# A change to a kernel

A Trainium2 kernel in raw Bass. Each change is traced through the code before it is run; then its result is given, and at the end why.

## The inputs

The reference program's inputs, by name, type and shape:

~~~text
x: float32 [16, 256, 256]
ctx_768: float32 [16, 77, 192]
mask_BxS2_bk0: bool [16, 77]
mask_BxS_bf1: bool [16, 256]
mask_BxS2_bf1: bool [16, 77]
L0_attn_W: float32 [256, 256]
L0_xattn_W_q: float32 [256, 512]
L0_xattn_W_k: float32 [192, 512]
L0_xattn_W_v: float32 [192, 512]
L0_xattn_W_o: float32 [512, 256]
L0_xattn_b_o: float32 [256]
L0_ffn_router_w: float32 [256, 8]
L0_ffn_router_b: float32 [8]
L0_ffn_W1: float32 [8, 256, 1024]
L0_ffn_b1: float32 [8, 1024]
L0_ffn_W2: float32 [8, 1024, 256]
L0_ffn_b2: float32 [8, 256]
L1_attn_ln1_g: float32 [256]
L1_attn_ln1_b: float32 [256]
L1_attn_ln2_g: float32 [256]
L1_attn_ln2_b: float32 [256]
L1_attn_time_mix_k: float32 [256]
L1_attn_time_mix_v: float32 [256]
L1_attn_time_mix_r: float32 [256]
L1_attn_time_decay: float32 [256]
L1_attn_time_first: float32 [256]
L1_attn_Wk: float32 [256, 256]
L1_attn_Wv: float32 [256, 256]
L1_attn_Wr: float32 [256, 256]
L1_attn_Wo: float32 [256, 256]
L1_attn_cmix_k: float32 [256]
L1_attn_cmix_r: float32 [256]
L1_attn_Wck: float32 [1024, 256]
L1_attn_Wcv: float32 [256, 1024]
L1_attn_Wcr: float32 [256, 256]
L1_xattn_Wq: float32 [256, 128]
L1_xattn_Wk: float32 [192, 128]
L1_xattn_Wv: float32 [192, 256]
L1_xattn_W_film_in: float32 [256, 512]
L1_xattn_b_film_in: float32 [512]
L1_xattn_W_film_out: float32 [256, 512]
L1_xattn_b_film_out: float32 [512]
L1_xattn_g_norm_in: float32 [256]
L1_xattn_b_norm_in: float32 [256]
L1_xattn_g_norm_out: float32 [256]
L1_xattn_b_norm_out: float32 [256]
L1_xattn_g_ffn: float32 [256]
L1_xattn_b_ffn: float32 [256]
L1_xattn_W1: float32 [256, 1024]
L1_xattn_b1: float32 [1024]
L1_xattn_W2: float32 [1024, 256]
L1_xattn_b2: float32 [256]
L1_xattn_log_dt: float32 [256]
L1_xattn_A_re: float32 [256, 64]
L1_xattn_A_im: float32 [256, 64]
L1_xattn_C_re: float32 [256, 64]
L1_xattn_C_im: float32 [256, 64]
L1_xattn_D_skip: float32 [256]
L1_xattn_mod_gate: float32 []
L1_ffn_weights: float32 [256, 256]
L1_ffn_scale: float32 [256]
L1_ffn_bias: float32 [256]
~~~

## The kernel

This version passes the check below. Parts that the changes do not touch are left out, as marked.

~~~python
from contextlib import ExitStack
import numpy as np
import concourse.bass as bass
from concourse import mybir
F32 = mybir.dt.float32
I32 = mybir.dt.int32
U32 = mybir.dt.uint32
U8 = mybir.dt.uint8
ALU = mybir.AluOpType
ACT = mybir.ActivationFunctionType
AX = mybir.AxisListType
P = 128
B, S, D = 16, 256, 256
KD = D // P
NT = B * S // P
# ... lines 16 to 51 left out
        last = nc.vector.bn_stats(st[:, t, :], x)
# ... lines 53 to 56 left out
        last = nc.vector.bn_aggr(mv[:, t, :], st[:, t, :])
# ... lines 58 to 69 left out
def attention_and_router(nc, args, X, k, hot, xs_dram, chunks, cxT, cxU, sent, scattered):
    WINDOW, KEYS = 64, 192
    J, C, H, DH, E = 77, 192, 8, 64, 8
    INNER = H * DH
    MB = INNER // P
    PAIRS = B // 2
    with ExitStack() as ctx:
        def sb(name, shape, dt=F32):
            return ctx.enter_context(nc.sbuf_tensor("A_" + name, shape, dt))
        def ps(name, shape):
            return ctx.enter_context(nc.psum_tensor("A_" + name, shape, F32))
        W, band = sb("W", [P, KD, D]), sb("band", [P, 2, KEYS])
        Wq, Wo, bo = sb("Wq", [P, KD, INNER]), sb("Wo", [P, MB, D]), sb("bo", [P, D])
# ... lines 83 to 89 stand in the diff
        stB, mvB, varB, rstdB = sb("stB", [P, 2, 6]), sb("mvB", [P, 2, 2]), sb("varB", [P, 2]), sb("rstdB", [P, 2])
        nmB, nmrB = sb("nmB", [P, 2]), sb("nmrB", [P, 2])
        stR, mvR, varR, rstdR = sb("stR", [P, 2, 6]), sb("mvR", [P, 2, 2]), sb("varR", [P, 2]), sb("rstdR", [P, 2])
        hA, hTA, qTA = sb("hA", [P, 2, 2, D]), sb("hTA", [P, KD, S]), sb("qTA", [P, KD, S])
        scA, prA, prTA = sb("scA", [P, 2, KEYS]), sb("prA", [P, 2, S]), sb("prTA", [P, 2, S])
        mxA, nmxA, smA, rsA = sb("mxA", [P, 2]), sb("nmxA", [P, 2]), sb("smA", [P, 2]), sb("rsA", [P, 2])
        ra = sb("ra", [P, 2, D])
        hB, hTB, qTB = sb("hB", [P, 2, D]), sb("hTB", [P, KD, S]), sb("qTB", [P, MB, S])
        scB, prB, prTB = sb("scB", [P, 2, H, J]), sb("prB", [P, 2, H, J]), sb("prTB", [J, H, 2, P])
# ... lines 99 to 101 left out
        top, at, atf = sb("top", [P, 2, 8]), sb("at", [P, 2, 8], U32), sb("atf", [P, NT])
        tri, picked, target = sb("tri", [P, P]), sb("picked", [P, NT, E]), sb("target", [P, NT], I32)
        ones, seen, rank = sent["ones"], sent["seen"], sent["rank"]
        p_turn, p_qo = ps("pturn", [P, 2, 256]), ps("pqo", [P, 2, 256])
        p_A = ps("pA", [P, 2, 256])
        p_qa = ps("pqa", [P, 2, 512])
        p_s = ps("ps", [P, 2, 512])
        p_out = ps("pout", [P, 512])
        p_context = (p_qa[:, 0, :], p_qa[:, 1, :], p_s[:, 0, :], p_s[:, 1, :], p_out[:],
                     p_turn[:].rearrange("p a b -> p (a b)"))
        a, b, r, ld, xl = groups(
            nc, ctx, ("A", "stats aggr var rstd h xh hTp hT qp qT scp sc nmx pr prTp prT op rs ra x"),
# ... lines 114 to 120 stand in the diff
            return X[:, 2 * i:2 * i + 2, :]
        def rank_place(i):
            return p_turn[:, 0, 2 * E:4 * E] if i < B - 2 else p_qo[:, 0, 0:2 * E]
        def context_slot(n):
            return p_context[n % len(p_context)]
        @block.sync
        def _(sp):
            def load_x(n):
                first, count = chunks[n]
                sp.dma_start(X[:, 2 * first:2 * (first + count), :],
# ... lines 131 to 140 stand in the diff
            load_x(1)
            sp.dma_start(Wq[:], args["L0_xattn_W_q"].rearrange("(k p) n -> p k n", p=P)).then_inc(ld["wq"], 16)
            sp.dma_start(Wv[:, 0, :], args["L0_xattn_W_v"][0:P]).then_inc(ld["wv"], 16)
            for half in range(2):
                sp.dma_start(Wv[64 * half:64 * half + 64, 1, :], args["L0_xattn_W_v"][P:C]).then_inc(ld["wv"], 16)
            sp.dma_start(mask[:], args["mask_BxS2_bk0"].rearrange("b j -> (b j)").partition_broadcast(P)).then_inc(ld["mask"], 16)
            load_x(2)
            sp.dma_start(Wo[:], args["L0_xattn_W_o"].rearrange("(k p) n -> p k n", p=P)).then_inc(ld["wo"], 16)
            sp.dma_start(bo[:], args["L0_xattn_b_o"].partition_broadcast(P)).then_inc(ld["wo"], 16)
            for n in range(3, len(chunks)):
                load_x(n)
            sp.dma_start(rw[:], args["L0_ffn_router_w"].rearrange("(k p) e -> p k e", p=P)).then_inc(ld["rw"], 16)
            sp.dma_start(rb[:], args["L0_ffn_router_b"].partition_broadcast(P)).then_inc(ld["rw"], 16)
            for e in range(E):
                sp.dma_start(xs_dram[e * B * S:(e + 1) * B * S].rearrange("(p b) d -> p (b d)", p=P)
                             .rearrange("p (c z) -> p c z", z=P),
                             k["zero"][:].unsqueeze(1).to_broadcast([P, B * S * D // P // P, P])).then_inc(ld["zeroed"], 16)
            sp.wait_ge(ld["zeroed"], 16 * E)
        @block.gpsimd
        def _(pool):
            nc.gpsimd.memset(band[:], 0.0).then_inc(ld["band"], 1)
            nc.gpsimd.memset(prA[:], 0.0).then_inc(ld["band"], 1)
            pool.wait_ge(ld["band"], 2)
            nc.gpsimd.affine_select(out=band[:], in_=band[:], compare_op=ALU.is_ge, fill=-1e9, base=WINDOW,
                                    pattern=[[64, 2], [-1, KEYS]], channel_multiplier=1).then_inc(ld["band"], 1)
            pool.wait_ge(ld["band"], 3)
            nc.gpsimd.affine_select(out=band[:], in_=band[:], compare_op=ALU.is_ge, fill=-1e9, base=WINDOW,
                                    pattern=[[-64, 2], [1, KEYS]], channel_multiplier=-1).then_inc(ld["band"], 1)
            nc.gpsimd.iota(number[:], [[1, E]], base=0, channel_multiplier=0,
                           allow_small_or_imprecise_dtypes=True).then_inc(ld["number"], 1)
            nc.gpsimd.memset(seen[:, 0, :], 0.0).then_inc(ld["ones"], 1)
            nc.gpsimd.memset(ones[:], 1.0).then_inc(ld["ones"], 1)
            pool.wait_ge(ld["ones"], 2)
            nc.gpsimd.affine_select(out=tri[:], in_=ones[:], compare_op=ALU.is_gt, fill=0.0, base=0,
                                    pattern=[[1, P]], channel_multiplier=-1).then_inc(ld["tri"], 1)
# ... lines 176 to 190 left out
            def scatter(i):
                pool.wait_ge(r["target"], i + 1)
                if i == 0:
                    pool.wait_ge(ld["zeroed"], 16 * E)
# ... lines 195 to 199 left out
            for n in range(B + 5):
                if n + 1 < B:
                    rstd(a, mvA, varA, rstdA, n + 1)
                if n == 1:
                    pool.wait_ge(ld["wo"], 32)
# ... lines 205 to 214 left out
        def _(dve):
# ... lines 216 to 235 left out
            def apply_A(i):
                past(dve, a["op"], i - 2)
                past(dve, a["xh"], i - 2)
                apply(a, mvA, rstdA, x_of(i), hA[:, i % 2], i)
            def add_h(i):
                dve.wait_ge(a["h"], i + 1)
                ve.tensor_tensor(x_of(i), x_of(i), hA[:, i % 2], ALU.add).then_inc(a["xh"], 1)
            def masked(i):
                dve.wait_ge(a["scp"], i + 1)
                past(dve, a["pr"], i - 1)
                for t in range(2):
                    last = ve.tensor_tensor_reduce(scA[:, t, :], p_A[:, t, 0:KEYS], band[:, t, :], 1.0, LOWEST,
                                                   ALU.add, ALU.max, mxA[:, t:t + 1])
                last.then_inc(a["sc"], 1)
                dve.wait_ge(a["sc"], i + 1)
                ve.tensor_scalar(nmxA[:], mxA[:], -1.0, None, ALU.mult).then_inc(a["nmx"], 1)
# ... lines 252 to 263 left out
            def scores(i, t):
                dve.wait_ge(b[f"s{t}"], i + 1)
                past(dve, b[f"e{t}"], i - 1)
                mb = bias[:, i:i + 1, :].to_broadcast([P, 4, J])
                for g in range(2):
                    last = ve.tensor_tensor(scB[:, t].rearrange("p (m g) j -> p g m j", g=2)[:, g],
                                            p_s[:, g, 0:4 * J].rearrange("p (h j) -> p h j", h=4), mb, ALU.add)
# ... lines 271 to 274 left out
                ve.tensor_tensor(scB[:, t], scB[:, t], mxB[:, t, :].unsqueeze(2).to_broadcast([P, H, J]),
                                 ALU.subtract).then_inc(b[f"sub{t}"], 1)
            def probs(i, t):
# ... lines 278 to 282 left out
                ve.tensor_tensor(prB[:, t], prB[:, t], rsB[:, t, :].unsqueeze(2).to_broadcast([P, H, J]),
# ... lines 284 to 294 left out
            def choose(i):
# ... lines 296 to 309 left out
                for t in range(2):
                    last = ve.tensor_scalar(hot[:, 2 * i + t, :], number[:], atf[:, 2 * i + t:2 * i + t + 1], None,
                                            ALU.is_equal)
                last.then_inc(r["hot"], 1)
            def count(i):
                dve.wait_ge(r["hot"], i + 1)
                if i == 0:
                    dve.wait_ge(ld["ones"], 2)
# ... lines 318 to 326 left out
                                                   1.0, 0.0, ALU.mult, ALU.add, rank[:, 2 * i + t:2 * i + t + 1])
                last.then_inc(r["rk"], 1)
                dve.wait_ge(r["rk"], i + 1)
                ve.scalar_tensor_tensor(out=target[:, 2 * i:2 * i + 2], in0=atf[:, 2 * i:2 * i + 2], scalar=float(B * S),
                                        in1=rank[:, 2 * i:2 * i + 2], op0=ALU.mult, op1=ALU.add).then_inc(r["target"], 1)
            def keep_keys(first, last):
                for n in range(first, last):
                    c, parity, m = n // 8, n // 4 % 2, n % 4
                    dve.wait_ge(ld["kp"], n + 1)
                    ve.tensor_copy(kT[:, m, parity, 4 * c:4 * c + 4, :],
# ... lines 337 to 342 stand in the diff
                if n == 0:
                    keep_keys(0, 6)
                if i + 1 < B:
                    stats_A(i + 1)
                if i < B:
                    add_h(i)
                if i + 1 < B:
                    apply_A(i + 1)
                if n == 0:
                    keep_keys(6, 10)
                if i < B:
                    masked(i)
                if n == 0:
                    keep_keys(10, 16)
                    dve.wait_ge(ld["mask"], 16)
                    ve.tensor_scalar(bias[:].rearrange("p b j -> p (b j)"), mask[:], 1.0, -LOWEST,
                                     ALU.subtract, ALU.mult).then_inc(ld["bias"], 1)
                    dve.wait_ge(ld["bias"], 1)
                if 0 <= n - 4 < B - 2:
                    count(n - 4)
                if n == B + 2:
                    number_rows(B - 2)
                if 0 <= j < B:
# ... lines 366 to 378 left out
                if 0 <= n - 3 < B:
                    if n == 3:
                        dve.wait_ge(ld["rw"], 32)
                        dve.wait_ge(ld["number"], 1)
# ... lines 383 to 390 left out
        def _(act):
            ac = nc.scalar
            def keep_context(n):
                act.wait_ge(ld["cxTp"], n + 1)
                to = cxT[:, n // 2, 4 * (n % 2):4 * (n % 2) + 4, :] if n < 4 else cxU[:, 4 * (n - 4):4 * (n - 4) + 4, :]
                ac.activation(to, context_slot(n)[:, 0:4 * J].rearrange("p (i j) -> p i j", i=4), ACT.Copy).then_inc(ld["cxT"], 1)
            def turned(s, h, i):
                act.wait_ge(s["hTp"], i + 1)
                ac.activation(h[0], h[1], ACT.Copy).then_inc(s["hT"], 1)
            def queries(i, half):
                act.wait_ge(b[("q01", "q23")[half]], i + 1)
                ac.activation(qTB[:, 2 * half:2 * half + 2, :], p_qa[:, half, :].rearrange("p (m q) -> p m q", m=2),
                              ACT.Copy, scale=float(DH) ** -0.5).then_inc(b[("qT01", "qT23")[half]], 1)
            def queries_A(i):
                act.wait_ge(a["qp"], i + 1)
                ac.activation(qTA[:], p_qo[:], ACT.Copy).then_inc(a["qT"], 1)
            def exps_A(i):
                act.wait_ge(a["nmx"], i + 1)
                act.wait_ge(ld["band"], 4)
                past(act, a["prTp"], i - 1)
                past(act, a["rs"], i - 1)
                for t in range(2):
                    last = ac.activation(prA[:, t, 64 * t:64 * t + KEYS], scA[:, t, :], ACT.Exp, bias=nmxA[:, t:t + 1],
                                         accum_out=smA[:, t:t + 1])
                last.then_inc(a["pr"], 1)
            def values(i):
                act.wait_ge(b["v"], i // 2 + 1)
                for parity, bank in ((0, p_out[0:J, :]), (1, p_turn[0:J].rearrange("p a b -> p (a b)"))):
                    ac.activation(v[:, parity, :], bank, ACT.Copy).then_inc(b["vcopy"], 1)
            def turned_probs_A(i):
                act.wait_ge(a["prTp"], i + 1)
                ac.activation(prTA[:], p_A[:], ACT.Copy).then_inc(a["prT"], 1)
            def apply_B(i):
                act.wait_ge(b["nmr"], i + 1)
                past(act, b["hTp"], i - 1)
                for t in range(2):
                    last = ac.activation(hB[:, t, :], x_of(i)[:, t, :], ACT.Identity, bias=nmrB[:, t:t + 1],
                                         scale=rstdB[:, t:t + 1])
                last.then_inc(b["h"], 1)
            def exps_B(i, t):
                act.wait_ge(b[f"sub{t}"], i + 1)
                past(act, b[f"T{t}"], i - 1)
                ac.activation(prB[:, t], scB[:, t], ACT.Exp).then_inc(b[f"e{t}"], 1)
            def attended(i):
# ... lines 435 to 437 left out
                for t in range(2):
                    last = ac.activation(ra[:, t, :], p_qo[:, t, :], ACT.Relu, scale=rsA[:, t:t + 1])
                last.then_inc(a["ra"], 1)
            def turned_probs_B(i, t):
                act.wait_ge(b[f"T{t}"], i + 1)
                src = p_qa if t == 0 else p_s
                ac.activation(prTB[:, :, t, :], src[0:J].rearrange("j a (c q) -> j (a c) q", q=P),
                              ACT.Copy).then_inc(b[f"prT{t}"], 1)
            def outputs(i):
                act.wait_ge(b["av"], i + 1)
                past(act, b["op"], i - 1)
                for half in range(2):
# ... lines 450 to 455 stand in the diff
                i, j = n, n - 1
                if i < B:
                    turned(a, (hTA[:], p_A[:]), i)
                if 0 <= j < B:
                    queries(j, 0)
                if i < B:
                    queries_A(i)
                if 0 <= j < B:
                    queries(j, 1)
                if i < B:
                    exps_A(i)
                if 0 <= j < B and j % 2 == 0:
                    values(j)
                if 0 <= n - 3 < B:
                    turned(r, (hTR[:], p_turn[:]), n - 3)
                if i < B:
                    turned_probs_A(i)
                if 0 <= j < B:
# ... lines 474 to 483 left out
                    outputs(j)
                if i < B:
                    turned(b, (hTB[:], p_turn[:]), i)
        @block.tensor
        def _(pe):
            te = nc.tensor
            def turn(out, h):
                for t in range(2):
                    for kb in range(KD):
# ... lines 493 to 504 stand in the diff
                    last.then_inc(ld["cxTp"], 1)
            def keys(first, last_n):
                def out(n):
                    return context_slot(n)[:, 0:4 * J].rearrange("p (i j) -> p i j", i=4)
                for pair in range(first, last_n, 2):
                    for n in (pair, pair + 1):
                        c, parity, m = n // 8, n // 4 % 2, n % 4
                        if n < 6:
                            pe.wait_ge(ld["cxT"], 8)
                        else:
                            pe.wait_ge(ld["kT"], n - 5)
                        te.matmul(out(n), Wk[:, 0, m * P:(m + 1) * P], cxT[:, parity, 4 * c:4 * c + 4, :], start=True,
                                  stop=False)
                    for n in (pair, pair + 1):
                        c, parity, m = n // 8, n // 4 % 2, n % 4
                        rows = slice(64 * (n % 2), 64 * (n % 2) + 64)
                        te.matmul(out(n), Wk[rows, 1, m * P:(m + 1) * P], cxU[rows, 8 * c + parity:8 * c + 8:2, :],
                                  start=False, stop=True).then_inc(ld["kp"], 1)
            def turn_A(i):
                pe.wait_ge(a["h"], i + 1)
                past(pe, a["prT"], i - 1)
                turn(p_A, hA[:, i % 2]).then_inc(a["hTp"], 1)
            def queries(i, half):
                pe.wait_ge(b["hT"], i + 1)
                past(pe, b["aT"], i - 1)
                for m in (2 * half, 2 * half + 1):
                    for kb in range(KD):
                        last = te.matmul(p_qa[:, half, (m % 2) * S:(m % 2 + 1) * S], Wq[:, kb, m * P:(m + 1) * P],
                                         hTB[:, kb, :], start=kb == 0, stop=kb == KD - 1)
                last.then_inc(b[("q01", "q23")[half]], 1)
            def queries_A(i):
                pe.wait_ge(a["hT"], i + 1)
                past(pe, a["ra"], i - 1)
                for e in range(KD):
                    for kb in range(KD):
                        last = te.matmul(p_qo[:, e, :], W[:, kb, e * P:(e + 1) * P], hTA[:, kb, :],
                                         start=kb == 0, stop=kb == KD - 1)
                last.then_inc(a["qp"], 1)
            def scores_A(i):
                pe.wait_ge(a["qT"], i + 1)
                for t in range(2):
                    for e in range(KD):
                        last = te.matmul(p_A[:, t, 0:KEYS], qTA[:, e, t * P:(t + 1) * P],
                                         hTA[:, e, 64 * t:64 * t + KEYS], start=e == 0, stop=e == KD - 1)
                last.then_inc(a["scp"], 1)
            def values(i):
# ... lines 551 to 553 left out
                banks = (p_out[0:J, :], p_turn[0:J].rearrange("p a b -> p (a b)"))
                for parity in range(2):
                    te.matmul(banks[parity], cxT[:, parity, i // 2, :], Wv[:, 0, :], start=True, stop=False)
                for parity in range(2):
                    rows = slice(64 * parity, 64 * parity + 64)
                    last = te.matmul(banks[parity], cxU[rows, i + parity, :], Wv[rows, 1, :], start=False, stop=True)
                last.then_inc(b["v"], 1)
            def scores_B(i, t):
# ... lines 562 to 567 left out
                for hd in range(H):
                    rows = slice(DH * (hd % 2), DH * (hd % 2) + DH)
                    last = te.matmul(p_s[:, hd % 2, (hd // 2) * J:(hd // 2 + 1) * J],
                                     qTB[rows, hd // 2, t * P:(t + 1) * P], kT[rows, hd // 2, i % 2, i // 2, :],
# ... lines 572 to 575 left out
                past(pe, b["hT"], min(i + 2, B - 1))
                pe.wait_ge(b["vcopy"], 2 * min((i + 2) // 2 + 1, B // 2))
                turn(p_turn, hR).then_inc(r["hTp"], 1)
            def turn_probs_A(i):
                pe.wait_ge(a["pr"], i + 1)
                for t in range(2):
                    for kb in range(2):
                        last = te.transpose(p_A[:, kb, t * P:(t + 1) * P], prA[:, t, kb * P:(kb + 1) * P], k["ident"][:])
                last.then_inc(a["prTp"], 1)
            def attend_A(i):
# ... lines 586 to 594 stand in the diff
                pe.wait_ge(b["vcopy"], 2 * min((i + 1) // 2 + 1, B // 2))
                past(pe, b["x"], i - 1)
                for t in range(2):
                    for m in range(MB):
                        last = te.matmul(p_out[:, t * D:(t + 1) * D], aT[:, m, t * P:(t + 1) * P], Wo[:, m, :],
                                         start=m == 0, stop=m == MB - 1)
                last.then_inc(b["op"], 1)
            def turn_probs_B(i, t):
                pe.wait_ge(b[f"pr{t}"], i + 1)
                if t:
                    pe.wait_ge(b["sc1"], i + 1)
                dst = p_qa if t == 0 else p_s
                for hd in range(H):
                    last = te.transpose(dst[0:J, hd // 4, (hd % 4) * P:(hd % 4 + 1) * P], prB[:, t, hd, :], k["ident"][:])
                last.then_inc(b[f"T{t}"], 1)
            def logits(i):
                pe.wait_ge(r["hT"], i + 1)
                for t in range(2):
                    for kb in range(KD):
                        last = te.matmul(p_turn[:, 0, t * E:(t + 1) * E], hTR[:, kb, t * P:(t + 1) * P], rw[:, kb, :],
                                         start=kb == 0, stop=kb == KD - 1)
                last.then_inc(r["lgp"], 1)
            def ranks(i):
                pe.wait_ge(r["hT"], i + 1 if i == B - 2 else min(i + 2, B))
                pe.wait_ge(r["seen"], i + 1)
                pe.wait_ge(ld["tri"], 1)
                tiles = slice(2 * i, 2 * i + 2)
                to = rank_place(i)
                te.matmul(to, tri[:], hot[:, tiles, :].rearrange("p n e -> p (n e)"), start=True, stop=False)
                te.matmul(to, ones[:], seen[:, tiles, :].rearrange("p n e -> p (n e)"), start=False,
                          stop=True).then_inc(r["rkp"], 1)
            def head_outputs(i):
                for t in range(2):
                    pe.wait_ge(b[f"prT{t}"], i + 1)
                for hd in range(H):
                    last = te.matmul(p_qa[DH * (hd % 2):DH * (hd % 2) + DH, hd // 4, (hd // 2 % 2) * S:(hd // 2 % 2 + 1) * S],
                                     v[:, i % 2, hd * DH:(hd + 1) * DH], prTB[:, hd].rearrange("j t q -> j (t q)"),
                                     start=True, stop=True)
                last.then_inc(b["av"], 1)
            def turn_B(i):
                pe.wait_ge(b["h"], i + 1)
                past(pe, r["lg"], i - 3)
                past(pe, r["rk"], i - 4)
                turn(p_turn, hB).then_inc(b["hTp"], 1)
            turn_context()
            pe.wait_ge(ld["w"], 16)
            pe.wait_ge(ld["wk"], 48)
            for n in range(B + 4):
                i, j, q, c = n, n - 1, n - 2, n - 3
                if n == 1:
                    pe.wait_ge(ld["kT"], 16)
                    pe.wait_ge(ld["wq"], 16)
                    pe.wait_ge(ld["wv"], 48)
                    pe.wait_ge(ld["wo"], 32)
                if n == 3:
                    pe.wait_ge(ld["rw"], 32)
                if i < B:
                    turn_A(i)
                if n == 0:
                    keys(0, 6)
                if 0 <= j < B:
                    queries(j, 0)
                if i < B:
                    queries_A(i)
                if 0 <= j < B:
                    queries(j, 1)
                if n == 0:
                    keys(6, 10)
                if i < B:
                    scores_A(i)
                if n == 0:
                    keys(10, 16)
                if 0 <= j < B and j % 2 == 0:
                    values(j)
                if 0 <= j < B:
                    scores_B(j, 0)
                if n == B + 2:
                    ranks(B - 2)
                if 0 <= c < B:
                    turn_R(c)
                if i < B:
                    turn_probs_A(i)
                if 0 <= j < B:
                    scores_B(j, 1)
# ... lines 679 to 697 left out
def place_rows(nc, args, hot, place, owner, source, W1, W2, loaded, sent, E, BLOCKS):
    with ExitStack() as ctx:
        def sb(name, shape, dt=F32):
            return ctx.enter_context(nc.sbuf_tensor("R_" + name, shape, dt))
        tot, row = sb("tot", [P, E]), sb("row", [P, NT, E])
# ... lines 703 to 707 left out
        c = semaphores(nc, ctx, "Rc", "number counts step place owner")
# ... lines 709 to 713 left out
        def _(pool):
            nc.gpsimd.iota(number_b[:], [[1, BLOCKS], [0, E]], base=0, channel_multiplier=0,
                           allow_small_or_imprecise_dtypes=True).then_inc(c["number"], 1)
        @block.vector
        def _(dve):
# ... lines 719 to 730 left out
            step(nc.vector.tensor_tensor_scan(end[:], sent["ones"][:, 0:E], nb[:], 0.0, ALU.mult, ALU.add))
            dve.wait_ge(c["number"], 1)
# ... lines 733 to 749 left out
        def _(pe):
            nc.tensor.matmul(p_tot[:, 0:E], sent["ones"][:], sent["seen"][:, NT, :], start=True,
                             stop=True).then_inc(c["counts"], 1)
def expert_blocks(nc, args, k, owner, source, xs_dram, ys_dram, W1, W2, loaded, scattered, E, F, BLOCKS, X, y, ahead, lw, folded_film,
# ... lines 754 to 756 left out
    with ExitStack() as ctx:
        def sb(name, shape, dt=F32):
            return ctx.enter_context(nc.sbuf_tensor("F_" + name, shape, dt))
# ... lines 760 to 767 left out
        N, NA, NC, G4, Q4, GC, F2, C = 64, 32, 8, 32, 4, 8, 2 * D, 192
# ... lines 769 to 787 left out
        row = spare[0:1, 3840:4864]
# ... lines 789 to 806 left out
        def _(sp):
            def load_film():
                WvT_in = args["L1_xattn_Wv"].rearrange("(k p) c -> p k c", p=P)
                sp.dma_start(WvT[:, :, 0:C], WvT_in).then_inc(c["film"], 16)
                sp.dma_start(WvT[:, :, C:2 * P], WvT_in[:, :, P:C]).then_inc(c["film"], 16)
# ... lines 812 to 818 left out
            def load_kernel():
                for half in range(2):
                    rows = slice(N * half, N * half + N)
                    cols = slice(P * half, P * half + P)
                    for n in ("A_re", "A_im", "C_re", "C_im"):
                        sp.dma_start(m[n.replace("_", "")][rows, :], args["L1_xattn_" + n][:, cols]).then_inc(c["load"], 16)
                    sp.dma_start(m["ldt"][rows, :],
# ... lines 826 to 903 left out
        def _(dve):
# ... lines 905 to 919 left out
            def add_b1(i):
                dve.wait_ge(dma[f"b1{i % 2}"], 16 * (i // 2 + 1))
                for f in range(2):
                    dve.wait_ge(s[f"up{f}"], i + 1)
                    past(dve, s[f"uTp{f}"], i - 1)
                    cols = slice(512 * f, 512 * f + 512)
# ... lines 926 to 952 left out
                ve.tensor_tensor(row[:, 0:D], row[:, 0:D], g_in[0:1, :], ALU.mult).then_inc(c["row"], 1)
# ... lines 954 to 1002 left out
            def short_powers(part):
# ... lines 1004 to 1006 left out
                if part >= 2:
                    dve.wait_ge(c[f"kp{part - 2}"], 1)
# ... lines 1009 to 1019 left out
            def eighth_power(part):
                z = pw[part % 2]
                product(z[:, :, :, :, 5:9], z[:, :, :, :, 1:5], z[:, :, :, :, 4], 4)
                if part:
                    dve.wait_ge(c[f"kp{part - 1}"], 1)
# ... lines 1025 to 1034 left out
            def keep_kernel(part):
                dve.wait_ge(c[f"kp{part}"], 1)
# ... lines 1037 to 1103 left out
        def _(act):
# ... lines 1105 to 1121 left out
            def keep_film(kb):
                act.wait_ge(c["vf"], kb + 1)
                nc.scalar.activation(Wvf[:, kb, :].rearrange("p (a f) -> p a f", a=2), p_k2, ACT.Copy,
# ... lines 1125 to 1144 left out
        def _(pe):
# ... lines 1146 to 1188 left out
            def kernel(part):
# ... lines 1190 to 1193 left out
                for g in range(GC):
                    for half in range(2):
                        rows = slice(N * half, N * half + N)
                        for r in range(2):
                            last = nc.tensor.matmul(p_k[:, half, part % 2, g].rearrange("p q c -> p (q c)"),
                                                    gp[rows, r, g].rearrange("p q a -> p (q a)"),
                                                    pw[part % 2][rows, r, g, :, 0:NC], start=r == 0, stop=r == 1)
                last.then_inc(c[f"kp{part}"], 1)
# ... lines 1202 to 1233 left out
def mixing_and_state_space(nc, args, k, place, ys_dram, cxT, cxU, out, ahead, lw, folded_film, folded_row, spectrum_in):
    J, C, H, DH, DM = 77, 192, 4, 32, 4 * D
# ... lines 1236 to 1240 left out
    with ExitStack() as ctx:
        def sb(name, shape, dt=F32):
            return ctx.enter_context(nc.sbuf_tensor("E_" + name, shape, dt))
        def ps(name, shape):
            return ctx.enter_context(nc.psum_tensor("E_" + name, shape, F32))
        w = {"sign": sb("sign", [P, KD, D]), "scale": sb("scale", [P, D]), "Wvf": sb("Wvf", [P, 2, 4 * D]),
             "VW": sb("VW", [J + 1, 4 * D])}
# ... lines 1248 to 1255 left out
        vmask, vbias = ahead["vmask"], sb("vbias", [P, J])
# ... lines 1257 to 1277 left out
        xT, qkT, kTz, heads = sb("xT", [P, KD, S]), sb("qkT", [P, S + J]), sb("kTz", [P, H, J]), sb("heads", [P, H, J])
        sc, wk, ex = sb("sc", [P, 2, H, J]), sb("wk", [P, 2, H, J]), sb("ex", [P, 2, H, J])
        m8 = sb("m8", [P, 4, 2, H, 8])
        nmx, sm, rs = sb("nmx", [P, 2, H]), sb("sm", [P, 2, H]), sb("rs", [P, 2, H])
        am, amT = sb("am", [P, 2, J]), sb("amT", [J + 1, S])
# ... lines 1283 to 1288 left out
        row = {n: rowb[n][:].unsqueeze(1).to_broadcast([P, 2, D]) for n in ROWS}
        d = semaphores(nc, ctx, "D", "init cols ag1 rs1 rsD h n1 T1 mA mB mix kp vp rp diff val gate r4 r123 ppn ex "
                       "num den inv rw state op x1 ag2 rs2 n2 xx1")
# ... lines 1292 to 1302 left out
        def _(sp):
# ... lines 1304 to 1311 left out
            for half in range(2):
                sp.dma_start(Wk[64 * half:64 * half + 64, 1, :], args["L1_xattn_Wk"][P:C]).then_inc(lw["first"], 16)
# ... lines 1314 to 1320 left out
            for n in ROWS:
                sp.dma_start(rowb[n][:], args[n].partition_broadcast(P)).then_inc(lw["rows"], 16)
            load(w["sign"], "L1_ffn_weights", "rows")
            sp.dma_start(w["scale"][:], args["L1_ffn_scale"].partition_broadcast(P)).then_inc(lw["rows"], 16)
# ... lines 1325 to 1329 left out
        def _(pool):
# ... lines 1331 to 1409 left out
            g.memset(amT[64:J + 1, :], 1.0).then_inc(d["init"], 1)
# ... lines 1411 to 1443 left out
        def _(dve):
# ... lines 1445 to 1488 left out
            def difference(t):
                dve.wait_ge(d["kp"], t + 1)
# ... lines 1491 to 1513 left out
            def gated(t):
# ... lines 1515 to 1518 left out
                v.scalar_tensor_tensor(out=num[:], in0=gate[:], scalar=1.0, in1=num[:], op0=ALU.add,
                                       op1=ALU.mult).then_inc(d["rw"], 1)
# ... lines 1521 to 1544 left out
            def keys(j):
                past(dve, e["sc"], j - 1)
                chained(v.tensor_scalar(vbias[:], vmask[:, j, :], 1.0, 1e30, ALU.subtract, ALU.mult))
                dve.wait_ge(e["qT"], j + 1)
                v.tensor_tensor(kTz[:], qkT[:, S:S + J].unsqueeze(1).to_broadcast([P, H, J]), heads[:],
                                ALU.mult).then_inc(e["kTz"], 1)
            def scores(j):
                dve.wait_ge(e["scp"], j + 1)
                settled()
                bias = vbias[:].unsqueeze(1).to_broadcast([P, H, J])
                for t in range(2):
                    last = v.scalar_tensor_tensor(out=sc[:, t], in0=p_S[:, t, 0:H * J].rearrange("p (h j) -> p h j", h=H),
                                                  scalar=float(DH) ** -0.5, in1=bias, op0=ALU.mult, op1=ALU.add)
                last.then_inc(e["sc"], 1)
                dve.wait_ge(e["sc"], j + 1)
            def take(j, turn):
                src = sc if turn == 0 else wk
# ... lines 1562 to 1570 left out
                for t in range(2):
                    for hd in range(H):
                        last = v.match_replace(wk[:, t, hd, :], m8[:, turn, t, hd, :], src[:, t, hd, :], TAKEN)
                chained(last)
            def average(j):
                settled()
                dve.wait_ge(e["ex"], j + 1)
                chained(v.scalar_tensor_tensor(out=ex[:], in0=wk[:], scalar=TAKEN, in1=ex[:], op0=ALU.is_equal, op1=ALU.mult))
# ... lines 1579 to 1585 left out
                chained(v.tensor_tensor(ex[:], ex[:], rs[:].unsqueeze(3).to_broadcast([P, 2, H, J]), ALU.mult))
# ... lines 1587 to 1657 left out
            def sign_and_scale():
                sign = w["sign"][:]
                dve.wait_ge(lw["rows"], 16 * (len(ROWS) + 2))
# ... lines 1661 to 1672 left out
            for n in range(B + 4):
# ... lines 1674 to 1726 left out
                if 0 <= c < B:
                    keys(c)
        @block.scalar
        def _(act):
# ... lines 1731 to 1738 left out
            def apply(L, x, y, sem):
                for a in range(2):
                    last = a_.activation(y[:, a, :], x[:, a, :], ACT.Identity, bias=L["nmr"][:, a:a + 1],
                                         scale=L["rs"][:, a:a + 1])
                last.then_inc(sem, 1)
            def again(h, y, r, sem):
                for a in range(2):
                    last = a_.activation(y[:, a, :], h[:, a, :], ACT.Copy, scale=r[:, a:a + 1])
                last.then_inc(sem, 1)
            def affine(y, x, scale, bias, count, first, sem):
                for m in range(count):
                    for kb in range(KD):
                        last = a_.activation(y[:, m, kb, :], x[:, kb, :], ACT.Identity,
                                             bias=bias[:, first + m, kb:kb + 1], scale=scale[:, first + m, kb:kb + 1])
# ... lines 1753 to 1775 left out
            def values(t):
                act.wait_ge(d["vp"], t + 1)
                past(act, d["state"], t - 1)
                past(act, d["rw"], t - 1)
                a_.activation(val[:], p_K[:, 2:4], ACT.Copy).then_inc(d["val"], 1)
# ... lines 1781 to 1783 left out
            def fall_4(t):
                act.wait_ge(d["diff"], t + 1)
                past(act, d["state"], t - 1)
                for kb in range(KD):
                    last = a_.activation(ex4[:, 3, kb, :], diff[:, kb, :], ACT.Relu, bias=decay[:, kb:kb + 1])
                last.then_inc(d["r4"], 1)
            def falls(t):
                past(act, d["rw"], t - 1)
                for kb in range(KD):
                    a_.activation(ex4[:, 2, kb, :], diff[:, kb, :], ACT.Relu, bias=nw[:, kb:kb + 1], scale=-1.0)
                    a_.activation(ex4[:, 0, kb, :], diff[:, kb, :], ACT.Relu, bias=col["time_first"][:, kb:kb + 1], scale=-1.0)
                    last = a_.activation(ex4[:, 1, kb, :], diff[:, kb, :], ACT.Relu, bias=nu[:, kb:kb + 1])
# ... lines 1796 to 1828 left out
            def turned(sem, to, i):
                act.wait_ge(sem, i + 1)
                a_.activation(xT[:], p_T[:], ACT.Copy).then_inc(to, 1)
            def queries(j):
                act.wait_ge(e["qk"], j + 1)
                past(act, e["kTz"], j - 1)
                a_.activation(qkT[:], p_T[:].rearrange("p a q -> p (a q)")[:, 0:S + J], ACT.Copy).then_inc(e["qT"], 1)
            def exps_E(j):
                act.wait_ge(e["nmx"], j + 1)
                past(act, e["am"], j - 1)
                for t in range(2):
                    for hd in range(H):
                        last = a_.activation(ex[:, t, hd, :], sc[:, t, hd, :], ACT.Exp, bias=nmx[:, t, hd:hd + 1])
                last.then_inc(e["ex"], 1)
            def context(j):
                act.wait_ge(e["vwp"], j + 1)
                a_.activation(w["VW"][0:J, :].rearrange("j (a f) -> j a f", a=2), p_S[0:J], ACT.Copy).then_inc(e["vw"], 1)
            def average(j):
# ... lines 1847 to 1849 left out
                a_.activation(amT[0:J, :], p_T[0:J, 0, :], ACT.Copy).then_inc(e["amT"], 1)
            def film(j, t):
                past(act, e["xb"], j - 1)
                act.wait_ge(e[f"fp{t}"], j + 1)
                a_.activation(fo[:, t, :], p_S[:, 1, 0:D], ACT.Copy).then_inc(e[f"fo{t}"], 1)
# ... lines 1855 to 1858 left out
            def turned_3(i):
                act.wait_ge(e["T3"], i + 1)
                for kb in range(KD):
                    last = a_.activation(xT[:, kb, :], p_T[:, kb, :], ACT.Identity, bias=bf[:, kb:kb + 1], scale=gf[:, kb:kb + 1])
                last.then_inc(e["n3T"], 1)
            def gelu(i, half):
                for bank in range(2):
                    act.wait_ge(e[f"gp{half}{bank}"], i + 1)
                    for q in (2 * bank, 2 * bank + 1):
                        fb = 4 * half + q
                        last = a_.activation(hid[:, fb, :], p_U[:, q, :], ACT.Gelu, bias=b1[:, fb:fb + 1])
# ... lines 1870 to 1883 left out
            for n in range(B + 4):
# ... lines 1885 to 1901 left out
                if 0 <= p < B:
                    turned(f["T6"], f["h6T"], p)
# ... lines 1904 to 1933 left out
                if 0 <= c < B:
                    turned(e["Th"], e["hT"], c)
# ... lines 1936 to 1944 left out
        def _(pe):
            te = nc.tensor
            def turn(x):
                for a in range(2):
                    for kb in range(KD):
                        last = te.transpose(p_T[:, kb, a * P:(a + 1) * P], x[:, a, kb * P:(kb + 1) * P], k["ident"][:])
                return last
            def rows_times(x, W):
                for a in range(2):
                    for kb in range(KD):
                        last = te.matmul(p_Y[:, a, :], x[:, kb, a * P:(a + 1) * P], W[:, kb, :],
# ... lines 1956 to 1961 left out
            def mixed(m, to):
                for o in range(KD):
                    for kb in range(KD):
                        last = te.matmul(to[:, o, :], Wkvr[:, m, kb, o * P:(o + 1) * P], mix[:, m, kb, :],
                                         start=kb == 0, stop=kb == KD - 1)
                return last
            def keys_D(n, t):
                pe.wait_ge(d["mix"], t + 1)
                latest(pe, (z["rl10"], n - 2), (d["ppn"], n - 1))
                mixed(0, p_K[:, 0:2]).then_inc(d["kp"], 1)
# ... lines 1972 to 1977 left out
            def out_product(n, t):
                pe.wait_ge(d["rw"], t + 1)
# ... lines 1980 to 1989 left out
            def channel(n, c, half):
                for bank in range(2):
# ... lines 1992 to 1995 left out
                    for q in (2 * bank, 2 * bank + 1):
                        for kb in range(KD):
                            fb = 4 * half + q
                            last = te.matmul(p_K[:, q, :], Wck[:, kb, fb * P:(fb + 1) * P], cmix[:, 0, kb, :],
                                             start=kb == 0, stop=kb == KD - 1)
                    last.then_inc(z[f"kkp{half}{bank}"], 1)
            def channel_out(n, c, a, first, end):
# ... lines 2003 to 2006 left out
                for fb in range(first, end):
                    last = te.matmul(p_Y[:, a, :], hid[:, fb, a * P:(a + 1) * P], Wcv[:, fb, :],
# ... lines 2009 to 2015 left out
            def queries_keys(j):
                pe.wait_ge(e["hT"], j + 1)
                for kb in range(KD):
                    te.matmul(p_T[:, 0, :], Wq[:, kb, :], xT[:, kb, :], start=kb == 0, stop=kb == KD - 1)
                rows = slice(64 * (j % 2), 64 * (j % 2) + 64)
                te.matmul(p_T[:, 1, 0:J], Wk[:, 0, :], cxT[:, j % 2, j // 2, :], start=True, stop=False)
                te.matmul(p_T[:, 1, 0:J], Wk[rows, 1, :], cxU[rows, j, :], start=False, stop=True).then_inc(e["qk"], 1)
            def scores(j):
# ... lines 2024 to 2026 left out
                for t in range(2):
                    last = te.matmul(p_S[:, t, 0:H * J], qkT[:, t * P:(t + 1) * P], kTz[:].rearrange("p h j -> p (h j)"),
                                     start=True, stop=True)
                last.then_inc(e["scp"], 1)
            def context(j):
                pe.wait_ge(e["sc"], j + 1)
                for q in range(2):
                    te.matmul(p_S[0:J, q, :], cxT[:, j % 2, j // 2, :], w["Wvf"][:, 0, q * 512:(q + 1) * 512], start=True, stop=False)
                for q in range(2):
                    rows = slice(64 * q, 64 * q + 64)
                    last = te.matmul(p_S[0:J, q, :], cxU[rows, j, :], w["Wvf"][rows, 1, q * 512:(q + 1) * 512],
                                     start=False, stop=True)
                last.then_inc(e["vwp"], 1)
            def turn_average(n, j):
                pe.wait_ge(e["am"], j + 1)
                latest(pe, (e["n3T"], n - 3), (d["mB"], n + 1))
                for t in range(2):
                    last = te.transpose(p_T[0:J, 0, t * P:(t + 1) * P], am[:, t, :], k["ident"][:])
                last.then_inc(e["amp"], 1)
            def film(j, t):
# ... lines 2047 to 2051 left out
                for q in range(2):
                    last = te.matmul(p_S[:, q, :], amT[:, t * P:(t + 1) * P], w["VW"][:, q * 512:(q + 1) * 512],
                                     start=True, stop=True)
                last.then_inc(e[f"fp{t}"], 1)
            def forward(i):
                pe.wait_ge(e["u"], 2 * i + 2)
                past(pe, e["g11"], i - 1)
                for a in range(2):
                    for part in range(2):
                        last = te.matmul(p_U[:, 2 * a + part, :], fourier["fwd"][:, part * P:(part + 1) * P], u[:, a, :],
                                         start=True, stop=True)
                last.then_inc(e["Up"], 1)
            def inverse(n, i):
                pe.wait_ge(e["Y"], 2 * i + 2)
                latest(pe, (z["gate2"], n - 1), (d["gate"], n), (f["xf"], n - 4))
                for a in range(2):
                    for part in range(2):
                        last = te.matmul(p_Y[:, a, :], inv[:, part, :], tA[:, 2 * a + part, :],
# ... lines 2070 to 2075 left out
            def hidden(i, half):
# ... lines 2077 to 2079 left out
                for bank in range(2):
                    if half:
                        pe.wait_ge(e[f"g0{bank}"], i + 1)
                    for q in (2 * bank, 2 * bank + 1):
                        fb = 4 * half + q
                        for kb in range(KD):
                            last = te.matmul(p_U[:, q, :], W1[:, kb, fb * P:(fb + 1) * P], xT[:, kb, :],
                                             start=kb == 0, stop=kb == KD - 1)
                    last.then_inc(e[f"gp{half}{bank}"], 1)
            def network(n, i, a, first, end):
                if a == 0:
                    latest(pe, (d["x1"], n), (z["g2"], n - 1), (f["z"], n - 4), (e["Yr"], n - 3))
                for fb in range(first, end):
                    if a == 0 and fb % 2 == 0:
                        pe.wait_ge(e[f"g{fb // 4}{fb // 2 % 2}"], i + 1)
                    last = te.matmul(p_Y[:, a, :], hid[:, fb, a * P:(a + 1) * P], W2[:, fb, :],
# ... lines 2096 to 2172 left out
def build(nc, args, out):
    E, F = 8, 1024
    BLOCKS = (B * S + E * (P - 1)) // P
    FB = F // P
    with ExitStack() as ctx:
        def sb(name, shape, dt=F32):
            return ctx.enter_context(nc.sbuf_tensor(name, shape, dt))
        k = {"ident": sb("ident", [P, P]), "zero": sb("zero", [P, P]), "minus_half": sb("minus_half", [P, 2])}
        cxT, cxU = sb("cxT", [P, 2, B // 2, 77]), sb("cxU", [P, B, 77])
# ... lines 2182 to 2186 left out
        lw = semaphores(nc, ctx, "Lw", "kvr columns masks rows first second third")
# ... lines 2188 to 2192 left out
        with ExitStack() as early:
# ... lines 2194 to 2197 left out
            sent = {"ones": early.enter_context(nc.sbuf_tensor("C_ones", [P, P], F32)),
                    "seen": seen,
                    "rank": early.enter_context(nc.sbuf_tensor("C_rank", [P, NT], F32))}
            loaded = list(semaphores(nc, early, "C", " ".join(f"w{e}" for e in range(E))).values())
            scattered = semaphores(nc, early, "Cx", "scattered")["scattered"]
            setup_constants(nc, k, early)
            attention_and_router(nc, args, X, k, hot, xs_dram, ((0, 1), (1, 1), (2, 2), (4, 4), (8, 4), (12, 4)),
                                 cxT, cxU, sent, scattered)
# ... lines 2206 to 2210 left out
        mixing_and_state_space(nc, args, k, place, ys_dram, cxT, cxU, out, ahead, lw, folded_film, folded_row, spectrum)
# ... lines 2212 to 2220 left out
    arrays, args = {}, {}
# ... lines 2222 to 2229 left out
        args[name] = nc.dram_tensor("in_" + name, a.shape, _mybir.dt.from_np(a.dtype), kind="ExternalInput").ap()
# ... lines 2231 to 2234 left out
        args[name] = nc.dram_tensor("in_" + name, a.shape, F32, kind="ExternalInput").ap()
# ... lines 2236 to 2239 left out
~~~

## The check

Each version is built for the chip and then run in the instruction-level simulator with its race detector on. The run must end, and the outputs must be finite and agree with the reference within bounds. A version can fail by a data race, a semaphore race, a deadlock, NaN or inf, wrong values, a read of memory that it has not written, or a refusal by the build. The simulator fills memory that was never written with NaN and refuses most reads of bytes that still belong to an earlier tile. The race detector takes semaphore waits and drains, with what follows from them, as order. Queue order serves between TensorE's matmuls and transposes, except in the row-tile case below; on another engine it does not order a compute instruction's write after an earlier compute instruction's read, whatever the distance. It also counts as data races, when nothing orders them, two engines on one PSUM bank and 32-partition quadrant, reads included; two matmuls from different row tiles of one tiling mode into one bank and quadrant; and two Pool instructions in which different Q7 cores both read or both write the same 16 partitions, the cores being counted from each operand's start partition. A wait on an engine's compute instruction covers its earlier compute instructions. Most reads of SBUF or PSUM bytes last written under another tensor's name are refused, padding included.

## Change 1, to the kernel above

~~~diff
--- before.py
+++ after.py
@@ -83,7 +83,7 @@
         Wk, Wv = sb("Wk", [P, 2, INNER]), sb("Wv", [P, 2, INNER])
         mask, bias = sb("mask", [P, B * J], U8), sb("bias", [P, B, J])
         rw, rb, number = sb("rw", [P, KD, E]), sb("rb", [P, E]), sb("number", [P, E])
-        cx, cxe = sb("cx", [J, B, P]), sb("cxe", [J, B, 2, C - P])
+        cx, cxe = sb("cx", [J, B, C]), sb("cxe", [J, B, 2, C - P])
         kT = sb("kT", [P, MB, 2, PAIRS, J])
         v = sb("v", [J, 2, INNER])
         stA, mvA, varA, rstdA = sb("stA", [P, 2, 6]), sb("mvA", [P, 2, 2]), sb("varA", [P, 2]), sb("rstdA", [P, 2])
@@ -114,7 +114,7 @@
             ("B", "xb stats aggr var rstd nm nmr h hTp hT q01 q23 qT01 qT23 v vcopy "
                     "s0 s1 sc0 sc1 mx0 mx1 sub0 sub1 e0 e1 sm0 sm1 rs0 rs1 pr0 pr1 T0 T1 prT0 prT1 av aT op x"),
             ("R", "stats aggr var rstd h hTp hT lgp lg top at atf hot seen0 seen rkp rk target"),
-            ("Ald", "w cx wk wq wv wo rw mask bias band number cxTp cxT kp kT zeroed ones tri"),
+            ("Ald", "w cx cxe wk wq wv wo rw mask bias band number cxTp cxT kp kT zeroed ones tri"),
             ("Ax", " ".join(f"x{n}" for n in range(len(chunks)))))
         block = ctx.enter_context(nc.Block())
         def x_of(i):
@@ -131,10 +131,8 @@
                              args["x"][first:first + count].rearrange("b (s p) d -> p (b s) d", p=P)
                              ).then_inc(xl[f"x{n}"], 16)
             load_x(0)
+            sp.dma_start(cx[:], args["ctx_768"].rearrange("b j c -> j b c")).then_inc(ld["cx"], 16)
             sp.dma_start(W[:], args["L0_attn_W"].rearrange("(k p) n -> p k n", p=P)).then_inc(ld["w"], 16)
-            sp.dma_start(cx[:], args["ctx_768"][:, :, 0:P].rearrange("b j c -> j b c")).then_inc(ld["cx"], 16)
-            for half in range(2):
-                sp.dma_start(cxe[:, :, half, :], args["ctx_768"][:, :, P:C].rearrange("b j c -> j b c")).then_inc(ld["cx"], 16)
             sp.dma_start(Wk[:, 0, :], args["L0_xattn_W_k"][0:P]).then_inc(ld["wk"], 16)
             for half in range(2):
                 sp.dma_start(Wk[64 * half:64 * half + 64, 1, :], args["L0_xattn_W_k"][P:C]).then_inc(ld["wk"], 16)
@@ -337,6 +335,8 @@
                                    context_slot(n)[:, 0:4 * J].rearrange("p (i j) -> p i j", i=4)).then_inc(ld["kT"], 1)
             stats_A(0)
             apply_A(0)
+            dve.wait_ge(ld["cx"], 16)
+            ve.tensor_copy(cxe[:, :, 0, :], cx[:, :, P:C]).then_inc(ld["cxe"], 1)
             dve.wait_ge(ld["band"], 4)
             for n in range(B + 4):
                 i, j, q = n, n - 1, n - 2
@@ -450,6 +450,8 @@
                     last = ac.activation(aT[:, 2 * half:2 * half + 2, :],
                                          p_qa[:, half, :].rearrange("p (m q) -> p m q", m=2), ACT.Copy)
                 last.then_inc(b["aT"], 1)
+            act.wait_ge(ld["cx"], 16)
+            ac.activation(cxe[:, :, 1, :], cx[:, :, P:C], ACT.Copy).then_inc(ld["cxe"], 1)
             for n in range(8):
                 keep_context(n)
             for n in range(B + 3):
@@ -493,12 +495,14 @@
                         last = te.transpose(out[:, kb, t * P:(t + 1) * P], h[:, t, kb * P:(kb + 1) * P], k["ident"][:])
                 return last
             def turn_context():
-                pe.wait_ge(ld["cx"], 48)
+                pe.wait_ge(ld["cx"], 16)
                 for n in range(8):
+                    if n == 4:
+                        pe.wait_ge(ld["cxe"], 2)
                     past(pe, ld["cxT"], n - len(p_context))
                     for i in range(4):
                         if n < 4:
-                            piece = cx[:, 2 * (4 * (n % 2) + i) + n // 2, :]
+                            piece = cx[:, 2 * (4 * (n % 2) + i) + n // 2, 0:P]
                         else:
                             piece = cxe[:, 4 * (n - 4) + i].rearrange("j h c -> j (h c)")
                         last = te.transpose(context_slot(n)[:, i * J:(i + 1) * J], piece, k["ident"][0:J, 0:J])
@@ -586,9 +590,11 @@
                 pe.wait_ge(a["prT"], i + 1)
                 pe.wait_ge(a["qT"], i + 1)
                 for t in range(2):
-                    for kb in range(2):
-                        last = te.matmul(p_qo[:, t, :], prTA[:, kb, t * P:(t + 1) * P], hA[:, i % 2, kb, :],
-                                         start=kb == 0, stop=kb == 1)
+                    te.matmul(p_qo[:, t, :], prTA[:, t, t * P:(t + 1) * P], hA[:, i % 2, t, :], start=t == 0, stop=False)
+                for t in range(2):
+                    rows = slice(64 * t, 64 * t + 64)
+                    last = te.matmul(p_qo[:, t, :], prTA[rows, 1 - t, t * P:(t + 1) * P], hA[rows, i % 2, 1 - t, :],
+                                     start=False, stop=t == 1)
                 last.then_inc(a["op"], 1)
             def project(i):
                 pe.wait_ge(b["aT"], i + 1)
~~~

### Trace

**Step 1. The hunks.**
- H1: `cx` grows from `[J, B, P]` to `[J, B, C]` (77 × 16 × 192 fp32).
- H2: new semaphore `ld["cxe"]`.
- H3: one DMA loads all of `ctx_768` into `cx`, `ld["cx"]` +16, ahead of the `W` load; the two DMAs into `cxe` are removed.
- H4: VectorE waits `ld["cx"] >= 16`, copies `cx[:, :, P:C]` into `cxe[:, :, 0, :]`, `ld["cxe"]` +1.
- H5: ScalarE does the same into `cxe[:, :, 1, :]`, `ld["cxe"]` +1.
- H6: `turn_context` waits 16 instead of 48, waits `ld["cxe"] >= 2` at `n == 4`, reads `cx[..., 0:P]`.
- H7: `attend_A` issues four matmuls into `p_qo` in a new order, with new flags and two 64-row operands.

**Step 2. Space (H1).** `cx` goes from 16 × 128 × 4 = 8192 to 16 × 192 × 4 = 12288 bytes per partition, 4 KiB more. Several allocations are left out, so the total cannot be formed.

**Step 3. `ld["cx"]` (H3, H6).** One DMA now increments it, so it ends at 16. The three printed waits all name 16, which means the whole load has landed. The removed block carried only increments, 32 in all, and the one printed wait for 48 was lowered. `ld["w"]` still counts to 16 from its own DMA.

**Step 4. `cxe` and its semaphore (H2, H4, H5).** Shapes: `cxe[:, :, 0, :]` is [77, 16, 64], and so is `cx[:, :, 128:192]`. The two engines write disjoint halves and only read `cx`. Can `pe.wait_ge(ld["cxe"], 2)` be met by different increments? There are exactly two, so 2 needs both. The first read of `cxe` is at `n == 4`, behind that wait, and both halves are then written under the name `cxe`. Both copies are SBUF to SBUF from partition 0, legal on either engine.

**Step 5. A cycle?** VectorE's copy follows `stats_A(0)` and `apply_A(0)`; their left-out bodies stood at the head of the VectorE stream before the change too, and `past(..., i - 2)` at i = 0 names a negative trip. ScalarE's copy precedes `keep_context(0)` and waits only on the DMA. TensorE at `n == 4` therefore waits on two instructions with no printed wait on TensorE. The batch indices of `piece` run 0, 2, 4, 6 at n = 0 and 9, 11, 13, 15 at n = 3, as before.

**Step 6. The arithmetic of H7.** `exps_A` writes `prA[:, t, 64 * t:64 * t + KEYS]`: keys 0–191 for t = 0, keys 64–255 for t = 1; the rest stays 0 from the memset. `prTA[:, kb, t*P:(t+1)*P]` holds keys of block kb for queries of block t. For t = 0 the new code takes block 0 whole and rows 0–63 of block 1, keys 128–191. For t = 1 it takes block 1 whole and rows 64–127 of block 0, keys 64–127. Only zero probabilities are dropped, so the sums intended are the old ones.

**Step 7. The flags.** `p_qo` is `[P, 2, 256]` fp32: 2048 bytes per partition, one bank, t = 0 in columns 0–255 and t = 1 in 256–511. The sequence for any i:
- M0: columns 0–255, 128 rows, `start=True`.
- M1: columns 256–511, 128 rows, `start=False`.
- M2: columns 0–255, rows 0–63, `start=False`.
- M3: columns 256–511, rows 64–127, `start=False, stop=True`.

Does M1 add onto the stale queries that `queries_A` left? The Trainium skill, "PSUM — Partial Sum Buffer", states that a first matmul clears the written bits over the whole bank on the quadrants it writes, and that a later group on disjoint columns may then begin without the flag and overwrite. M0 writes all 128 partitions, so M1 overwrites, and M2 and M3 add. The flags give right values at i = 0, at i = 7 and at i = 15 alike.

**Step 8. M2 and M3.** M2's operands `prTA[rows, 1, 0:128]` and `hA[rows, i % 2, 1, :]` start at partition 0 with 64 rows. M3's operands start at partition 64 with 64 rows. The Trainium skill, "TensorE: Matmul & The Clock Gate", states that the row of the tile position follows the operands' start partition and that matmuls in distinct row groups run concurrently. These are two row tiles of one tiling mode, 64 × 128. Both outputs span 128 partitions, all four quadrants, of the one bank of `p_qo`.

Is anything placed between them? The loop `for t in range(2)` issues them back to back. The only waits, `a["prT"]` and `a["qT"]`, stand before M0, and `last.then_inc(a["op"], 1)` follows M3. Nothing orders M2's completion before M3's start. The check grants queue order between TensorE instructions except across row tiles of one tiling mode, and counts two matmuls from different row tiles of one tiling mode into one bank and quadrant, with nothing to order them, as a data race. Disjoint columns do not help: the PSUM page of the Trainium skill says different row tiles cannot use one bank at the same time, and that software must keep them apart.

**Step 9. Testing against neighbours.** `keys` and `values` also pair rows 0–63 with rows 64–127, but their outputs go to different banks: `context_slot(n)` and `context_slot(n + 1)`, or `p_out` and `p_turn`. `kernel(part)` indexes `p_k` by `half`, and its allocation is left out. `attend_A` is a printed place where both row tiles land in one 2 KiB tensor back to back. Even a different placement would not part them cleanly, as Step 7's flags need both halves in one bank.

**Step 10. Remaining reads of H7.** `hA[rows, i % 2, ...]` and `prTA[rows, ...]` are subsets of what the old loop read behind the same waits. Matmuls complete in program order, so `a["op"]` on M3 still covers M0 to M2 for `attended` and `apply_A`. The operands are legal: start partitions 0 and 64, 256 output columns.

**Step 11. Weighing.** The context changes close on `pe.wait_ge(ld["cxe"], 2)` and the three waits for 16. Space is unknown, with small growth, so a refusal is only a slim possibility. The pair M2, M3 is unordered on every schedule and is first met at `attend_A(0)`. The forecast is a data race: a PSUM bank conflict between two row tiles in the bank of `p_qo`.

Verdict before the run: it fails with a data race (chance of passing: 6 in 100).

### Result

The version failed with a data race.

~~~text
PsumBankConflict: PSUM bank conflict (core 0): PE WRITE(A_pqo) and the earlier PE WRITE(A_pqo) both use PSUM bank 1, partitions 0-31, and nothing orders them: the earlier instruction is PE instruction #83 and engine PE is only synchronized with PE instructions through #80. PSUM collision: two Tensor Engine matmuls from different row tiles (stationary operands at SBUF partitions 0 and 64, tiling mode 64x128) write the same PSUM bank quadrant (partitions 0-127 and 0-127) without ordering. The PE array runs different row tiles of one tiling mode concurrently; on trn2 this is NRT error 1004 (PSUM_COLLISION) at 4 or more fp32 columns per matmul and silently wrong sums at 1-2 columns.
Prior Instruction I-2930 :  PE Matmult out=[dt.float32@A_pqo_set:[[512, 128], [1, 256]]] in=[dt.float32@A_hA_set+256:[[1024, 64], [1, 256]], dt.float32@A_prTA_set+256:[[512, 64], [1, 128]]] start_tensor_calc=False stop_tensor_calc=False tile_size=(64, 128) tile_position=(0, 0) 
Current Instruction I-2931 :  PE Matmult out=[dt.float32@A_pqo_set+256:[[512, 128], [1, 256]]] in=[dt.float32@A_hA_set+65536:[[1024, 64], [1, 256]], dt.float32@A_prTA_set+32896:[[512, 64], [1, 128]]] start_tensor_calc=False stop_tensor_calc=True tile_size=(64, 128) tile_position=(64, 0)  update:S[A_op]++1
~~~

## Trying a fix

Step 8 found this fault: its M2 and M3 are I-2930 (PE #83, tile position 0) and I-2931 (tile position 64), both in bank 1 of `A_pqo`, with PE synchronized only through #80. A repair can make M3 wait for M2's completion.

~~~diff
--- before.py
+++ after.py
@@ -111,5 +111,5 @@
                      p_turn[:].rearrange("p a b -> p (a b)"))
         a, b, r, ld, xl = groups(
-            nc, ctx, ("A", "stats aggr var rstd h xh hTp hT qp qT scp sc nmx pr prTp prT op rs ra x"),
+            nc, ctx, ("A", "stats aggr var rstd h xh hTp hT qp qT scp sc nmx pr prTp prT oph op rs ra x"),
             ("B", "xb stats aggr var rstd nm nmr h hTp hT q01 q23 qT01 qT23 v vcopy "
                     "s0 s1 sc0 sc1 mx0 mx1 sub0 sub1 e0 e1 sm0 sm1 rs0 rs1 pr0 pr1 T0 T1 prT0 prT1 av aT op x"),
@@ -594,6 +594,10 @@
                 for t in range(2):
                     rows = slice(64 * t, 64 * t + 64)
+                    if t:
+                        pe.wait_ge(a["oph"], i + 1)
                     last = te.matmul(p_qo[:, t, :], prTA[rows, 1 - t, t * P:(t + 1) * P], hA[rows, i % 2, 1 - t, :],
                                      start=False, stop=t == 1)
+                    if t == 0:
+                        last.then_inc(a["oph"], 1)
                 last.then_inc(a["op"], 1)
             def project(i):
~~~

M2 alone raises `a["oph"]`, once per trip, so `i + 1` means that M2 of trip i has completed before M3 starts. The next trip's M2 follows `queries_A`, which waits for `a["ra"]` of the trip before. The wait names an earlier instruction of the same queue, so it closes no cycle. The risks are one more semaphore, the space total that cannot be formed, and a fault in the flags or context copies that the race hid; all look small. Chance of passing: 88 in 100.

The patched version passed the check.

The pass bears out the order: M3 now waits for M2's completion through `a["oph"]`. It also bears out what the race had hidden: Step 7's single `start=True` gave values within bounds, and the context copies raised no fault. The patch cures the fault and keeps every hunk of the change. It gives up only the overlap of M2 with M3. The patched version was not run on a chip.

## Why change 1 failed

The deciding rule is in the message and in the Trainium skill, "PSUM — Partial Sum Buffer": different row tiles of one tiling mode may not write one bank and quadrant unordered, disjoint columns included. Before the change all four matmuls of `attend_A` used 128 rows, so queue order served.

A chip would meet the fault too: at 256 fp32 columns per matmul both sources give error 1004 (not run on a chip).

The trace in hindsight. Step 8 decided it, and the message confirms Step 7's single bank.

Step 2 left the space total unformed; the build was accepted, which settles it. Step 5 rested on the left-out bodies of `stats_A` and `apply`; the patched version ran to its end, so no cycle blocked the context copies. Step 9 rested on the left-out allocation of `p_k`; the patched version showed no conflict there. Step 7's claim that a single `start=True` gives right values was untested in the failing run; the patched version keeps those flags and agrees with the reference within bounds. The trace named no second fault, and none showed.

To carry over. When a change slices matmul operands into different row tiles of one tiling mode, such as 64 rows from partition 0 and 64 rows from partition 64, add up the bytes of the PSUM tensor and check whether the outputs share a bank and quadrant. If they do, queue order does not separate them: a wait or an explicit drain can, or the outputs can be placed so that they share no bank and quadrant, or the matmuls can keep 128 rows as before the change.
